# A change to a kernel

A Trainium2 kernel in raw Bass. Each change is traced through the code before it is run; then its result is given, and at the end why.

## The inputs

From the reference program:

~~~python
kernel_name = 'mk_seq_preln_d1_jaxref_r4_fa48b6'
_drawn_inputs = setup_inputs
def setup_inputs(seed: int=0):
    np.random.seed(seed)
    _w = jnp.asarray
    def _L0_attn_setup():
        import jax, jax.numpy as jnp
        import numpy as np
        H = 16
        W = 128
        NEG = -1000000000.0
        key = jax.random.key(seed)
        k1, k2 = jax.random.split(key)
        x = jax.random.normal(k1, (4, 1024, 256), dtype=jnp.float32)
        w_qkv = jax.random.normal(k2, (256, 768), dtype=jnp.float32) * 0.02
        return {'x': x, 'w_qkv': w_qkv}
    _L0_attn_in = _L0_attn_setup()
    def _L0_ffn_setup():
        import jax, jax.numpy as jnp
        import numpy as np
        ALPHA = 1.702
        LIMIT = 7.0
        K = 2
        key = jax.random.key(seed)
        ks = jax.random.split(key, 4)
        B, S, H, E, I = (1, 256, 256, 8, 256)
        return {'hidden_states': jax.random.normal(ks[0], (B, S, H), jnp.float32), 'router_weight': jax.random.normal(ks[1], (E, H), jnp.float32), 'router_bias': jnp.zeros((E,), jnp.float32), 'gate_up_proj': jax.random.normal(ks[2], (E, H, 2 * I), jnp.float32) * 0.02, 'gate_up_bias': jnp.zeros((E, 2 * I), jnp.float32), 'down_proj': jax.random.normal(ks[3], (E, I, H), jnp.float32) * 0.02, 'down_bias': jnp.zeros((E, H), jnp.float32)}
    _L0_ffn_in = _L0_ffn_setup()
    _d = {'L0_attn_x': _L0_attn_in['x'], 'L0_attn_w_qkv': _L0_attn_in['w_qkv'], 'L0_ffn_router_weight': _L0_ffn_in['router_weight'], 'L0_ffn_router_bias': _L0_ffn_in['router_bias'], 'L0_ffn_gate_up_proj': _L0_ffn_in['gate_up_proj'], 'L0_ffn_gate_up_bias': _L0_ffn_in['gate_up_bias'], 'L0_ffn_down_proj': _L0_ffn_in['down_proj'], 'L0_ffn_down_bias': _L0_ffn_in['down_bias']}
    _x0 = _d['L0_attn_x']
    _d['L0_attn_x'] = jax.random.normal(jax.random.fold_in(jax.random.key(seed), 1), (32, 512, 256), dtype=_x0.dtype)
    del _x0
    return _d
def setup_inputs(seed=0):
    import zlib
    import numpy as np
    out = dict(_drawn_inputs(seed))
    spreads = {'L0_ffn_router_bias': (0.0, 2.0),
     'L0_ffn_gate_up_bias': (0.0, 0.439),
     'L0_ffn_down_bias': (0.0, 0.1)}
    factors = {'L0_attn_w_qkv': 2.871}
    for name, (base, spread) in spreads.items():
        noise = np.random.default_rng([zlib.crc32(name.encode()), seed]).standard_normal(out[name].shape)
        drawn = base * np.exp(spread * noise) if base else spread * noise
        out[name] = jnp.asarray(drawn.astype(out[name].dtype))
    for name, factor in factors.items():
        out[name] = (out[name] * factor).astype(out[name].dtype)
    return out
~~~

## The kernel

This version passes the check below. Parts that the changes do not touch are left out, as marked.

~~~python
from contextlib import ExitStack
import concourse.bass as bass
from concourse import mybir
F32 = mybir.dt.float32
F22 = mybir.dt.float32r
BF16 = mybir.dt.bfloat16
U32 = mybir.dt.uint32
I32 = mybir.dt.int32
ALU = mybir.AluOpType
ACT = mybir.ActivationFunctionType
X = mybir.AxisListType.X
P = 128
EPS = 1e-5
HEADS = 16
HD = 16
HALF = HEADS // 2
GROUP = 4
NGROUP = HEADS // GROUP
HROW = 32
Q_PART = (0, 0, 1, 0, 2, 1)
K_PART = (0, 1, 0, 2, 0, 1)
STRIPS = len(Q_PART)
KROWS = STRIPS * HD
UNITS = 3
CROWS = 3
TOPK = 2
ALPHA = 1.702
LIMIT = 7.0
class Step:
    def __init__(self, turn, const, in_loop, n, unroll):
        self.turn, self.const, self.in_loop, self.n, self.unroll = turn, const, in_loop, n, unroll
    def back(self, d):
        if not self.in_loop and not 0 <= self.const - d < self.n:
            return None
        return Step(self.turn, self.const - d, self.in_loop, self.n, self.unroll)
    @property
    def par(self):
        return self.const % 2
    @property
    def index(self):
        return self.turn * self.unroll + self.const if self.in_loop else self.const
    def count(self, per, k=0):
        return self.value(self.unroll * per, self.const * per + k)
    def count_par(self, per, k=0, ring=2):
        return self.value(self.unroll // ring * per, self.const // ring * per + k)
    def value(self, per_turn, first):
        assert first > 0 or not self.in_loop
        return self.turn * per_turn + first if self.in_loop else first
def reach(engine, sem, value):
    if not isinstance(value, int) or value > 0:
        engine.wait_ge(sem, value)
def wait_apart(engine, sem, value, passed):
    engine.wait_ge(sem, value)
    engine.sem_inc(passed, 1)
def pipeline(engine, n, before, after, body, ahead=1, unroll=2):
    last = n - ahead
    for i in range(before):
        body(Step(0, i, False, n, unroll))
    assert (last - before) % unroll == 0 and unroll % 2 == 0
    with engine.Fori(0, (last - before) // unroll) as turn:
        for u in range(unroll):
            body(Step(turn, before + u, True, n, unroll))
    for i in range(last, n + after):
        body(Step(0, i, False, n, unroll))
# ... lines 65 to 80 left out
def ticket(step, name):
    if step.in_loop:
# ... lines 83 to 86 left out
    before = sum(len(uses_at(i, step.n)) for i in range(step.const))
    return before + uses_at(step.const, step.n).index(name)
def steps(engine, i, slot, when, does):
    shift = SHIFTS.get(engine, {})
    for at, w, name, lag, _ in SCHEDULE:
        if 2 * at + "ab".index(w) + shift.get(name, 0) == 2 * slot + "ab".index(when) and i.back(lag):
            does(name, i.back(lag))
def block_kernel(nc, x_in, w_qkv, router_w, router_b, gu_w, gu_b, dn_w, dn_b, out):
    NB, L, D = x_in.shape
    NW = L // P
    KC = D // P
    E, _, F2 = gu_w.shape
    FI = F2 // 2
    T = NB * L
    NT = T // P
    CAP = T + P
    SPARE = E * CAP
    SLOTS = TOPK * NT + E
    QK_CHUNKS = 2 * KC
    assert NW == 4 and D == 256 and HEADS * HD == D and E == 8
    x_rows = x_in.rearrange("b (n p) d -> b p n d", p=P)
    out_rows = out.rearrange("b (n p) d -> b p n d", p=P)
    parts_dram = nc.dram_tensor("qk_parts", [2, 2, 3, D, L], BF16).ap()
    x2_dram = nc.dram_tensor("x2_rows", [NB, P, NW, D], F32).ap()
    sorted_dram = nc.dram_tensor("expert_in", [SPARE + E * P, D], F32).ap()
    y_dram = nc.dram_tensor("expert_out", [SLOTS * P, D], F32).ap()
    ctx = ExitStack()
    with ctx:
        def sb(name, shape, dt=F32, where=ctx):
            return where.enter_context(nc.sbuf_tensor(name, shape, dt))
        def sem(name):
            return ctx.enter_context(nc.semaphore(name))
        ident = sb("ident", [P, P])
        ident_bf = sb("ident_bf", [P, P], BF16)
        pos_all = sb("pos_all", [P, NT * TOPK])
        ypos = sb("ypos", [P, NT * TOPK], U32)
        w_all = sb("w_all", [P, NT * TOPK])
# ... lines 124 to 127 left out
        biases_loaded = sem("biases_loaded")
        a_mem = ExitStack()
        A = lambda name, shape, dt=F32: sb(name, shape, dt, a_mem)
        wqkv = A("wqkv", [P, KC, 3 * D])
        rw = A("rw", [E, D])
        rwT = A("rwT", [P, KC, HROW])
# ... lines 134 to 138 left out
        xin = A("xin", [P, NW, D])
        xn = A("xn", [P, NW, D])
# ... lines 141 to 143 left out
        xnT = A("xnT", [P, 2, KC, L])
        parts = A("parts", [P, 3, QK_CHUNKS, L], BF16)
        resid = A("resid", [P, 2, L])
        qs = A("qs", [P, 2, HEADS, L], BF16)
        ks = A("ks", [P, 2, HEADS, L], BF16)
        vt = A("vt", [P, 2, NW, HEADS, HROW])
# ... lines 150 to 156 left out
        oT = A("oT", [P, L])
        osum = A("osum", [P, NW, GROUP])
        onorm = A("onorm", [P, 2, NW, GROUP * HD])
        x2 = A("x2", [P, 2, NW, D])
        h2 = A("h2", [P, 2, NW, D])
        h2T = A("h2T", [P, KC, L])
# ... lines 163 to 167 left out
        pick = A("pick", [P, NW, TOPK])
        onehot = A("onehot", [P, NW * TOPK, E])
        chosen = A("chosen", [P, NW, E], BF16)
        rank = A("rank", [P, NW, E])
        place = A("place", [P, NW * TOPK, E])
        posf = A("posf", [P, NW * TOPK])
        pos = A("pos", [P, 2, NW * TOPK], U32)
        ps_mem = ExitStack()
        bankA = ps_mem.enter_context(nc.psum_tensor("rowsA", [P, 512], F32))
        bankB = ps_mem.enter_context(nc.psum_tensor("rowsB", [P, 2, 512], F32))
        keysA = ps_mem.enter_context(nc.psum_tensor("keysA", [P, 512], F32))
        keysB = ps_mem.enter_context(nc.psum_tensor("keysB", [P, 2, 512], F32))
        attn = ps_mem.enter_context(nc.psum_tensor("attn", [P, 512], F32))
        bank = ps_mem.enter_context(nc.psum_tensor("shared_bank", [P, 512], F32))
        bank_bf = bank[:, :].bitcast(BF16)
# ... lines 183 to 188 stand in the diff
        x_loaded = sem("x_loaded")
        ln1_seq = sem("ln1_seq")
        ln1_rstd = sem("ln1_rstd")
        xn_ready = sem("xn_ready")
        bank_full = sem("bank_full")
        bank_free = sem("bank_free")
        hi_ready = sem("hi_ready")
        mid_ready = sem("mid_ready")
        lo_ready = sem("lo_ready")
        parts_written = [sem(f"parts_written{h}") for h in range(2)]
        stacked = [[sem(f"stacked{p}{h}") for h in range(2)] for p in range(2)]
        rows_ready = sem("rows_ready")
        max_done = sem("max_done")
        c_seq = sem("c_seq")
# ... lines 203 to 212 left out
        ln2_rstd = sem("ln2_rstd")
        h2_ready = sem("h2_ready")
        route_seq = sem("route_seq")
        route_exp = sem("route_exp")
        chosen_ready = sem("chosen_ready")
        place_seq = sem("place_seq")
        pos_ready = sem("pos_ready")
        scattered = [sem(f"scattered{p}") for p in range(2)]
        with a_mem, ps_mem:
            block = a_mem.enter_context(nc.Block())
            @block.sync
            def _(sp):
                sp.dma_start(xin[:, :, :], x_rows[0]).then_inc(x_loaded, 16)
                sp.dma_start(wqkv[:, :, :], w_qkv.rearrange("(k p) n -> p k n", p=P)).then_inc(const_loaded, 16)
# ... lines 227 to 232 stand in the diff
                    for qk in range(2):
# ... lines 234 to 239 stand in the diff
                        for s, part in enumerate(which):
                            src = parts_dram[p.par, qk, part, half * P:(half + 1) * P, :]
                            sp.dma_start(dst[s * HD:(s + 1) * HD, p.par, half * HALF:(half + 1) * HALF, :],
                                         src.rearrange("(h e) t -> e h t", e=HD)).then_inc(stacked[p.par][half], 16)
                def c_rows(b, i, half):
                    sp.wait_ge(bank_free, ticket(i, f"c{half}") + 1)
                    for c in range(CROWS):
                        n = HALF * NW
                        dst = qs[KROWS + c:KROWS + c + 1, b.par, half * HALF:(half + 1) * HALF, :]
                        sp.dma_start(dst.rearrange("o h (n t) -> o (h n) t", t=P),
                                     crow[c * n:(c + 1) * n, half, :]).then_inc(c_landed[b.par][half], 16)
                def body(i):
                    nxt, p, s, t, f = (i.back(d) for d in (-1, 0, 1, 2, 3))
                    if t:
                        if t.back(2):
                            wait_apart(sp, x2_stored[t.par], t.count_par(16), passed_sp)
                            sp.wait_ge(h2_ready, t.count(1, -1))
                        sp.dma_start(x2[:, t.par, :, :], x_rows[t.index]).then_inc(res_loaded[t.par], 16)
                        c_rows(t, i, 1)
                    if nxt:
                        sp.wait_ge(xn_ready, nxt.count(1))
                        sp.dma_start(xin[:, :, :], x_rows[nxt.index]).then_inc(x_loaded, 16)
                    if f:
                        sp.wait_ge(x2_added, f.count(NGROUP, NGROUP))
                        sp.dma_start(x2_dram[f.index], x2[:, f.par, :, :]).then_inc(x2_stored[f.par], 16)
                    if p:
                        write_parts(p, 0)
                        stack(p, 0)
                    if s:
                        c_rows(s, i, 0)
# ... lines 270 to 279 stand in the diff
                def link(ins):
                    done[0] += 1
                    ins.then_inc(pool_seq, 1)
                    pool.wait_ge(pool_seq, done[0])
                def iota(dst, pattern, channel=0):
                    link(pool.iota(dst, pattern, base=0, channel_multiplier=channel,
                                   allow_small_or_imprecise_dtypes=True))
                link(pool.memset(ident[:, :], 0.0))
                link(pool.memset(upper[:, :], 1.0))
                link(pool.memset(ones_bf[:, :], 1.0))
                link(pool.memset(half_neg[:, :], -0.5))
                iota(iota_e[:, :], [[1, E + 1]])
                iota(run[:, :], [[CAP, E]])
                iota(region[:, :], [[CAP, E + 1]])
                link(pool.affine_select(out=ident[:, :], in_=ident[:, :], compare_op=ALU.not_equal, fill=1.0, base=0,
                                        pattern=[[-1, P]], channel_multiplier=1))
                link(pool.affine_select(out=upper[:, :], in_=upper[:, :], compare_op=ALU.is_gt, fill=0.0, base=0,
                                        pattern=[[1, P]], channel_multiplier=-1))
# ... lines 298 to 305 stand in the diff
                    pool.tensor_scalar(rstd[:, which, :], mv[:, which, :, 1], EPS, None, ALU.add).then_inc(done, 1)
                    pool.wait_ge(done, b.count(2, 1))
                    pool.tensor_tensor(rstd[:, which, :], rstd[:, which, :], half_neg[:, :], ALU.pow).then_inc(done, 1)
                def split(p, i, c):
                    reach(pool, parts_written[c // 2], p.count(32))
                    wait_apart(pool, bank_free, ticket(i, f"qk{c}") + 1, passed_pool)
                    r = resid[:, c % 2, :]
                    pool.tensor_copy(parts[:, 1, c, :], r).then_inc(mid_ready, 1)
                    pool.wait_ge(mid_ready, p.count(4, c + 1))
                    pool.tensor_tensor(parts[:, 2, c, :], r, parts[:, 1, c, :], ALU.subtract).then_inc(lo_ready, 1)
                def add_heads(b, i, g):
                    pool.wait_ge(bank_free, ticket(i, f"o{g}") + 1)
                    pool.wait_ge(res_loaded[b.par], b.count_par(16, 16))
                    cols = x2[:, b.par, :, g * GROUP * HD:(g + 1) * GROUP * HD]
                    pool.tensor_tensor(cols, cols, onorm[:, g % 2, :, :], ALU.add).then_inc(x2_added, 1)
                def scatter(f):
                    wait_apart(pool, pos_ready, f.count(1, 1), passed_pool)
                    for c in range(NW * TOPK):
                        pool.indirect_dma_start(
                            sorted_dram, bass.IndirectOffsetOnAxis(pos[:, f.par, c:c + 1], 0),
# ... lines 326 to 331 stand in the diff
                            rstd_of(0, ln1_seq, ln1_rstd, b)
                        elif name == "stats2":
                            rstd_of(1, ln2_seq, ln2_rstd, b)
                        elif name[:2] == "qk":
                            split(b, i, int(name[2]))
                        elif name in ("o0", "o1", "o2", "o3"):
                            add_heads(b, i, int(name[1]))
                        elif name == "scatter":
                            scatter(b)
                    for slot in range(HEADS):
                        steps("pool", i, slot, "a", does)
                        steps("pool", i, slot, "b", does)
                pipeline(pool, NB, A_BEFORE, A_AFTER, body)
                for q in range(2):
                    pool.wait_ge(scattered[q], 16 * NW * TOPK * (NB // 2))
            @block.scalar
            def _(act):
                act.wait_ge(const_ready, 1)
                act.wait_ge(rw_turned, 1)
                act.copy(rwT[:, :, 0:E], bank[:, 0:KC * E].rearrange("p (k e) -> p k e", k=KC)).then_inc(rw_ready, 1)
                def exps(t, h):
# ... lines 353 to 357 left out
                    act.activation(dst[:, 0:WA], keysA[:, :], ACT.Exp, scale=HD ** -0.5).then_inc(exp_done, 1)
                    act.wait_ge(keys_ready, t.count(2 * HEADS, 2 * h + 2))
                    act.activation(dst[:, WA:].rearrange("p (w c) -> p w c", w=2), keysB[:, :, 0:3 * P], ACT.Exp,
                                   scale=HD ** -0.5).then_inc(exp_done, 1)
# ... lines 362 to 365 left out
                def body(i):
# ... lines 367 to 369 left out
                    def does(name, b):
                        if name in ("c0", "c1"):
                            half = int(name[1])
                            if b.back(1):
                                act.wait_ge(c_landed[1 - b.par][half], b.back(1).count_par(16 * CROWS, 16 * CROWS))
                            take(name, crow[:, half, :], bank_bf[0:CROWS * HALF * NW, 0:P])
# ... lines 376 to 379 left out
                        elif name in ("v0", "v1"):
                            w = 2 * int(name[1])
                            take(name, vt[:, b.par, w:w + 2, :, 0:HD],
# ... lines 383 to 395 left out
                    t = i.back(2)
# ... lines 397 to 401 left out
                pipeline(act, NB, A_BEFORE, A_AFTER, body)
            @block.vector
            def _(dve):
# ... lines 405 to 413 left out
                    dve.wait_ge(rs, b.count(2, 2))
                    for n in range(NW):
                        last = dve.tensor_scalar(dst(n), src(n), mv[:, which, n, 0:1], rstd[:, which, n:n + 1],
                                                 ALU.subtract, ALU.mult)
                    last.then_inc(ready, 1)
                def ln1_stats(b):
                    dve.wait_ge(x_loaded, b.count(16, 16))
                    norm(0, ln1_seq, b, lambda n: xin[:, n, :])
                def ln1_apply(b, i):
                    if i is not None:
                        dve.wait_ge(bank_full, ticket(i, "xt1") + 1)
                    dve.wait_ge(ln1_seq, b.count(2, 2))
                    apply(0, ln1_rstd, xn_ready, b, lambda n: xin[:, n, :], lambda n: xn[:, n, :])
                dve.wait_ge(const_loaded, 48)
                dve.wait_ge(const_ready, 1)
# ... lines 429 to 434 stand in the diff
                                      ALU.max, negate=True).then_inc(max_done, 1)
                    for u in range(2):
                        dve.wait_ge(rows_ready, s.count(UNITS * HEADS, UNITS * h + 2 + u))
                        dve.tensor_reduce(negmax[:, h, 1 + u:2 + u], bankB[:, u, 0:3 * P], X, ALU.max,
                                          negate=True).then_inc(max_done, 1)
                def c_parts(s, i, half):
                    before = (i, "c1") if half == 0 else (i, "c0")
                    src = negmax[:, half * HALF:(half + 1) * HALF, :].rearrange("p h n -> p (h n)")
                    dve.wait_ge(max_done, s.count(UNITS * HEADS, UNITS * HALF * (half + 1)))
                    if half == 1 or s.back(1):
                        dve.wait_ge(bank_full, ticket(*before) + 1)
                    dve.tensor_copy(cpart[:, 0, :], src).then_inc(c_seq, 1)
                    dve.wait_ge(c_seq, s.count(8, 4 * half + 1))
                    dve.tensor_tensor(crest[:, :], src, cpart[:, 0, :], ALU.subtract).then_inc(c_seq, 1)
                    dve.wait_ge(c_seq, s.count(8, 4 * half + 2))
                    dve.tensor_copy(cpart[:, 1, :], crest[:, :]).then_inc(c_seq, 1)
                    dve.wait_ge(c_seq, s.count(8, 4 * half + 3))
                    dve.tensor_tensor(cpart[:, 2, :], crest[:, :], cpart[:, 1, :], ALU.subtract).then_inc(c_seq, 1)
                def divide(b, i, g):
                    dve.wait_ge(bank_full, ticket(i, f"o{g}") + 1)
                    o = bank[:, :].rearrange("p (n h c) -> p n h c", n=NW, h=GROUP)
                    dve.reciprocal(osum[:, :, :], o[:, :, :, HD]).then_inc(osum_ready, 1)
                    dve.wait_ge(osum_ready, b.count(NGROUP, g + 1))
                    reach(dve, x2_added, b.count(NGROUP, g - 1))
                    dve.tensor_tensor(onorm[:, g % 2, :, :].rearrange("p n (h c) -> p n h c", h=GROUP), o[:, :, :, 0:HD],
                                      osum[:, :, :].unsqueeze(3).broadcast_to([P, NW, GROUP, HD]),
                                      ALU.mult).then_inc(bank_free, 1)
                def route_logits(f, i):
                    dve.wait_ge(bank_full, ticket(i, "turn") + 1)
                    dve.tensor_tensor(logit[:, :, :], bank[:, 0:P].rearrange("p (n e) -> p n e", n=NW)[:, :, 0:E],
                                      rbias[:, :].unsqueeze(1).broadcast_to([P, NW, E]), ALU.add).then_inc(bank_free, 1)
# ... lines 466 to 468 left out
                    dve.tensor_tensor(logit[:, :, :], logit[:, :, :],
                                      lsum[:, 0, :].unsqueeze(2).broadcast_to([P, NW, E]), ALU.add).then_inc(route_seq, 1)
                def route_pick(f):
# ... lines 472 to 476 left out
                    dve.tensor_tensor(score[:, :, :], score[:, :, :],
                                      lsum[:, 1, :].unsqueeze(2).broadcast_to([P, NW, E]), ALU.mult).then_inc(route_seq, 1)
# ... lines 479 to 486 left out
                    dve.tensor_copy(w_all[:, bass.ds(f.count(NW * TOPK), NW * TOPK)].rearrange("p (n s) -> p n s", s=TOPK),
                                    top[:, :, 0:TOPK])
                    dve.wait_ge(route_seq, f.count(8, 7))
                    dve.tensor_copy(pick[:, :, :], top_i[:, :, 0:TOPK]).then_inc(route_seq, 1)
                    dve.wait_ge(route_seq, f.count(8, 8))
                    dve.tensor_tensor(onehot[:, :, :], iota_e[:, 0:E].unsqueeze(1).broadcast_to([P, NW * TOPK, E]),
                                      pick[:, :, :].rearrange("p n s -> p (n s)").unsqueeze(2)
                                      .broadcast_to([P, NW * TOPK, E]), ALU.is_equal).then_inc(chosen_ready, 1)
                    dve.wait_ge(chosen_ready, f.count(2, 1))
                    oh = onehot[:, :, :].rearrange("p (n s) e -> p n s e", s=TOPK)
                    dve.tensor_tensor(chosen[:, :, :], oh[:, :, 0, :], oh[:, :, 1, :], ALU.add).then_inc(chosen_ready, 1)
                def route_rank(f, i):
                    dve.wait_ge(bank_full, ticket(i, "rank") + 1)
                    dve.tensor_tensor(rank[:, :, :], bank[:, 0:NW * E].rearrange("p (n e) -> p n e", n=NW),
                                      run[:, :].unsqueeze(1).broadcast_to([P, NW, E]), ALU.add).then_inc(place_seq, 1)
                    dve.wait_ge(place_seq, f.count(3, 1))
                    dve.tensor_tensor(run[:, :], run[:, :], bank[:, NW * E:(NW + 1) * E], ALU.add).then_inc(bank_free, 1)
                def route_place(f):
                    dve.tensor_tensor(place[:, :, :].rearrange("p (n s) e -> p n s e", s=TOPK),
                                      onehot[:, :, :].rearrange("p (n s) e -> p n s e", s=TOPK),
                                      rank[:, :, :].unsqueeze(2).broadcast_to([P, NW, TOPK, E]),
# ... lines 508 to 511 left out
                    reach(dve, scattered[f.par], f.count_par(16 * NW * TOPK))
                    dve.tensor_copy(pos_all[:, bass.ds(f.count(NW * TOPK), NW * TOPK)], posf[:, :])
                    dve.tensor_copy(pos[:, f.par, :], posf[:, :]).then_inc(pos_ready, 1)
                def body(i):
                    def does(name, b):
# ... lines 517 to 525 left out
                        elif name == "norm2":
                            reach(dve, scattered[b.par], b.count_par(16 * NW * TOPK))
# ... lines 528 to 544 left out
                    s = i.back(1)
# ... lines 546 to 550 left out
                pipeline(dve, NB, A_BEFORE, A_AFTER, body)
            @block.tensor
            def _(pe):
                pe.wait_ge(const_loaded, 48)
                pe.wait_ge(const_ready, 1)
# ... lines 556 to 559 left out
                def row_scores(s, h):
                    if h % HALF == 0:
                        half = h // HALF
                        pe.wait_ge(stacked[s.par][half], s.count_par(2 * STRIPS * 16, 2 * STRIPS * 16))
                    q, k = qs[0:KROWS, s.par, h, :], ks[0:KROWS, s.par, h, :]
# ... lines 565 to 571 left out
                def key_scores(t, h):
                    if h % HALF == 0:
                        pe.wait_ge(c_landed[t.par][h // HALF], t.count_par(16 * CROWS, 16 * CROWS))
                    q, k = qs[0:KROWS + CROWS, t.par, h, :], ks[0:KROWS + CROWS, t.par, h, :]
# ... lines 576 to 582 left out
                def weigh_values(b, g):
# ... lines 584 to 586 left out
                    for w, c0, n, q0 in plan:
                        for q in range(GROUP):
                            h = g * GROUP + q
                            last = pe.matmul(attn[q * HROW:(q + 1) * HROW, q0:q0 + n], vt[:, b.par, w, h, :],
                                             prob[:, g % 2, q, c0:c0 + n], start=(w == 0), stop=(w == NW - 1),
                                             tile_position=(0, q * HROW), skip_group_check=True)
# ... lines 593 to 597 left out
                def body(i):
                    def does(name, b):
# ... lines 600 to 609 left out
                        elif name[:2] == "qk":
                            c = int(name[2])
                            col = (c % 2) * D + (c // 2) * P
# ... lines 613 to 615 left out
                        elif name in ("v0", "v1"):
                            for n in range(2):
                                w = 2 * int(name[1]) + n
                                for k in range(KC):
                                    last = pe.matmul(bank[:, n * D:(n + 1) * D], xnT[:, b.par, k, w * P:(w + 1) * P],
                                                     wqkv[:, k, 2 * D:], start=(k == 0), stop=(k == KC - 1))
# ... lines 622 to 632 left out
                        elif name == "route":
                            for k in range(KC):
                                for n in range(NW):
                                    last = pe.matmul(bank[n * HROW:(n + 1) * HROW, 0:P], rwT[:, k, :],
                                                     h2T[:, k, n * P:(n + 1) * P], start=(k == 0), stop=(k == KC - 1),
                                                     tile_position=(0, n * HROW), skip_group_check=True)
# ... lines 639 to 648 left out
                    s, t = i.back(1), i.back(2)
# ... lines 650 to 656 left out
                pipeline(pe, NB, A_BEFORE, A_AFTER, body)
        RING = 4
        b_mem = ExitStack()
        M = lambda name, shape, dt=F32: sb(name, shape, dt, b_mem)
        wst = M("wst", [P, RING, KC * F2 + FI // P * D])
        w_hi = M("w_hi", [P, E, KC * F2 + FI // P * D], F22)
        w_lo = M("w_lo", [P, E, KC * F2 + FI // P * D], F22)
        tile_expert = M("tile_expert", [P, SLOTS], I32)
        tile_row = M("tile_row", [P, SLOTS], I32)
        bdn = M("bdn", [P, E, D])
        zeros = M("zeros", [P, D])
# ... lines 668 to 680 left out
        xt = M("xt", [P, RING, D])
        step = M("step", [P, E - 1])
        back = M("back", [P, NT * TOPK])
        hT = M("hT", [P, 2, D])
        hT_hi = M("hT_hi", [P, 2, D], F22)
        hT_lo = M("hT_lo", [P, 2, D], F22)
# ... lines 687 to 695 left out
        yt = M("yt", [P, RING, D])
# ... lines 697 to 706 left out
        padded = sem("padded")
# ... lines 708 to 727 left out
        with b_mem, pb_mem:
            block = b_mem.enter_context(nc.Block())
            def slots(engine, body):
                pipeline(engine, SLOTS, B_BEFORE, B_AFTER, body, ahead=0, unroll=RING)
            def load_expert(engine, ring, b):
                engine.reg_load(ring[b.const % RING], tile_expert[0:1, bass.ds(b.count(1), 1)])
            def expert_of(engine, ring, b):
                return engine.snap(ring[b.const % RING], min_val=0, max_val=E - 1)
            @block.sync
            def _(sp):
                gate_up = gu_w.rearrange("e (k p) f -> e p k f", p=P)
                down = dn_w.rearrange("e (k p) f -> e p k f", p=P)
                for e in range(E):
                    q = e % RING
                    if e >= RING:
                        sp.wait_ge(wlo_ready, e - RING + 1)
                    sp.dma_start(wst[:, q, 0:KC * F2].rearrange("p (k f) -> p k f", k=KC), gate_up[e])\
# ... lines 745 to 752 stand in the diff
                def body(i):
                    b, d = i.back(0), i.back(ST)
                    if b:
                        reach(sp, xT_done, b.count(1, 1 - RING))
                        q = b.const % RING
                        sp.dma_start(xt[:, q, :], sorted_dram[bass.ds(row_of(b), P), :]).then_inc(xt_loaded[q], 16)
                    if d:
                        sp.wait_ge(y_ready, d.count(1, 1))
                        q = d.const % RING
                        sp.dma_start(y_dram[bass.ds(d.count(P), P), :], yt[:, q, :]).then_inc(y_stored[q], 16)
                slots(sp, body)
                for q in range(RING):
                    sp.wait_ge(y_stored[q], 16 * (SLOTS // RING))
            @block.gpsimd
            def _(pool):
                for n, (dst, step, size, channel) in enumerate(((iota_p, 0, 1, 1), (iota_j, P, NT, 0),
                                                                 (iota_s, 1, SLOTS, 0))):
                    pool.iota(dst[:, :], [[step, size]], base=0, channel_multiplier=channel,
                              allow_small_or_imprecise_dtypes=True).then_inc(iotas_ready, 1)
# ... lines 772 to 779 stand in the diff
                                            zeros[:, :], None).then_inc(padded, 16)
                def body(i):
                    x, a = i.back(0), i.back(TURN)
                    if x:
                        pool.wait_ge(hT_ready, x.count(1, 1))
                        reach(pool, gu_done, x.count(1, -1))
                        pool.tensor_tensor(hT_lo[:, x.par, :], hT[:, x.par, :], hT_hi[:, x.par, :],
                                           ALU.subtract).then_inc(hTlo_ready, 1)
                    if a:
                        pool.wait_ge(hidT_ready, a.count(1, 1))
                        reach(pool, dn_done, a.count(1, -1))
                        pool.tensor_tensor(hidT_lo[:, a.par, :], hidT[:, a.par, :], hidT_hi[:, a.par, :],
                                           ALU.subtract).then_inc(hidTlo_ready, 1)
                slots(pool, body)
            @block.vector
            def _(dve):
                links = [0]
                def link(ins):
                    links[0] += 1
                    ins.then_inc(table_seq, 1)
                    dve.wait_ge(table_seq, links[0])
                dve.wait_ge(iotas_ready, 4)
                link(dve.tensor_scalar(padf[:, :], run[:, :], iota_p[:, 0:1], None, ALU.add))
                dve.tensor_copy(pad[:, :], padf[:, :]).then_inc(pads_ready, 1)
                link(dve.tensor_tensor(cnt[:, :], run[:, :], region[:, 0:E], ALU.subtract))
                link(dve.tensor_tensor(over[:, :, :], cnt[:, :].unsqueeze(2).broadcast_to([P, E, NT]),
                                       iota_j[:, :].unsqueeze(1).broadcast_to([P, E, NT]), ALU.is_gt))
                link(dve.tensor_reduce(tiles[:, :], over[:, :, :], X, ALU.add))
                link(dve.memset(start[:, 0:1], 0.0))
                for e in range(E):
                    link(dve.tensor_tensor(start[:, e + 1:e + 2], start[:, e:e + 1], tiles[:, e:e + 1], ALU.add))
                link(dve.tensor_tensor(cmp[:, :, 0:E], iota_s[:, :].unsqueeze(2).broadcast_to([P, SLOTS, E]),
                                       start[:, 1:].unsqueeze(1).broadcast_to([P, SLOTS, E]), ALU.is_ge))
                link(dve.tensor_reduce(eid[:, :], cmp[:, :, 0:E], X, ALU.add))
                link(dve.scalar_tensor_tensor(shift[:, :], start[:, :], -float(P), region[:, :], ALU.mult, ALU.add))
                link(dve.tensor_tensor(cmp[:, :, :], eid[:, :].unsqueeze(2).broadcast_to([P, SLOTS, E + 1]),
                                       iota_e[:, :].unsqueeze(1).broadcast_to([P, SLOTS, E + 1]), ALU.is_equal))
                link(dve.tensor_tensor(cmp[:, :, :], cmp[:, :, :],
                                       shift[:, :].unsqueeze(1).broadcast_to([P, SLOTS, E + 1]), ALU.mult))
                link(dve.tensor_reduce(rowf[:, :], cmp[:, :, :], X, ALU.add))
                link(dve.scalar_tensor_tensor(rowf[:, :], iota_s[:, :], float(P), rowf[:, :], ALU.mult, ALU.add))
                dve.tensor_copy(tile_row[:, :], rowf[:, :])
                link(dve.tensor_scalar(eid[:, :], eid[:, :], float(E - 1), None, ALU.min))
# ... lines 823 to 828 left out
                dve.wait_ge(biases_loaded, 32)
                experts = [dve.alloc_register(f"dve_expert{u}") for u in range(RING)]
                def body(i):
                    g, a, d = i.back(GU), i.back(HID), i.back(BIAS)
                    if d:
                        e = expert_of(dve, experts, d)
                        dve.wait_ge(dn_done, d.count(1, 1))
                        q = d.const % RING
                        reach(dve, y_stored[q], d.count_par(16, 0, RING))
                        dve.tensor_tensor(yt[:, q, :], psD[:, d.par, 0:D],
                                          bdn[:, bass.ds(e, 1), :].rearrange("p o f -> p (o f)"), ALU.add)\
# ... lines 840 to 847 left out
                    if g:
                        dve.wait_ge(gu_done, g.count(1, 1))
                        dve.tensor_tensor(pre[:, g.par, :], psG[:, g.par, :],
                                          bgu[:, bass.ds(e, 1), :].rearrange("p o f -> p (o f)"), ALU.add)\
# ... lines 852 to 857 left out
                    if g:
                        dve.wait_ge(pre_ready, g.count(1, 1))
                        dve.tensor_scalar(gate[:, g.par, :], pre[:, g.par, 0:FI], LIMIT, None, ALU.min)\
                            .then_inc(gate_ready, 1)
                        dve.tensor_scalar(up[:, g.par, :], pre[:, g.par, FI:], LIMIT, -LIMIT, ALU.min, ALU.max)
                slots(dve, body)
                link(dve.tensor_tensor(step[:, :], shift[:, 1:E], shift[:, 0:E - 1], ALU.subtract))
                wide = [P, NT * TOPK, E - 1]
                beyond = cmp[:, 0:NT * TOPK, 0:E - 1]
                link(dve.tensor_tensor(beyond, pos_all[:, :].unsqueeze(2).broadcast_to(wide),
                                       region[:, 1:E].unsqueeze(1).broadcast_to(wide), ALU.is_ge))
                link(dve.tensor_tensor(beyond, beyond,
                                       step[:, :].unsqueeze(1).broadcast_to(wide), ALU.mult))
                link(dve.tensor_reduce(back[:, :], beyond, X, ALU.add))
                link(dve.tensor_scalar(pos_all[:, :], pos_all[:, :], shift[:, 0:1], None, ALU.subtract))
# ... lines 873 to 879 stand in the diff
                def body(i):
                    x, g, a = i.back(0), i.back(GU), i.back(TURN)
                    if x:
                        act.wait_ge(xT_done, x.count(1, 1))
                        reach(act, hTlo_ready, x.count(1, -1))
                        act.copy(hT[:, x.par, :], psX[:, x.par, 0:D])
                        reach(act, gu_done, x.count(1, -1))
                        act.copy(hT_hi[:, x.par, :], psX[:, x.par, 0:D]).then_inc(hT_ready, 1)
                    if a:
                        act.wait_ge(turned, a.count(1, 1))
                        reach(act, hidTlo_ready, a.count(1, -1))
                        act.mul(hidT[:, a.par, :], psA[:, a.par, 0:FI], 0.5)
                        reach(act, dn_done, a.count(1, -1))
                        act.mul(hidT_hi[:, a.par, :], psA[:, a.par, 0:FI], 0.5).then_inc(hidT_ready, 1)
                    if g:
# ... lines 895 to 898 left out
                slots(act, body)
            @block.tensor
            def _(pe):
# ... lines 902 to 904 left out
                def product(dst, hi, lo, e, first, width):
                    for k in range(KC):
                        cols = slice(first + k * width, first + (k + 1) * width)
                        rhs = [w[:, bass.ds(e, 1), cols].rearrange("p o f -> p (o f)") for w in (w_hi, w_lo)]
# ... lines 909 to 913 left out
                def body(i):
                    x, g, a, d = i.back(0), i.back(GU), i.back(TURN), i.back(DN)
                    if x:
                        q = x.const % RING
# ... lines 918 to 940 left out
                    if d:
                        pe.wait_ge(hidTlo_ready, d.count(1, 1))
                        reach(pe, y_ready, d.count(1, -1))
                        last = product(psD[:, d.par, 0:D], hidT_hi[:, d.par, :], hidT_lo[:, d.par, :], e, KC * F2, D)
                        last.then_inc(dn_done, 1)
                slots(pe, body)
        c_mem = ExitStack()
        C = lambda name, shape, dt=F32: sb(name, shape, dt, c_mem)
        res = C("res", [P, 2, NW, D])
        yg = C("yg", [P, 2, NW * TOPK, D])
        posc = C("posc", [P, 2, NW * TOPK], U32)
        wc = C("wc", [P, 2, NW * TOPK])
        posc_ready = sem("posc_ready")
        gathered = [sem(f"gathered{q}") for q in range(2)]
        resc_loaded = [sem(f"resc_loaded{q}") for q in range(2)]
        wc_ready = sem("wc_ready")
        mixed = sem("mixed")
        stored = [sem(f"stored{q}") for q in range(2)]
# ... lines 959 to 972 stand in the diff
                                                bass.IndirectOffsetOnAxis(posc[:, b.par, c:c + 1], 0))\
                            .then_inc(gathered[b.par], 16)
                batches(pool, body)
            @block.sync
            def _(sp):
                def body(b):
                    reach(sp, stored[b.par], b.count_par(16))
                    sp.dma_start(res[:, b.par, :, :], x2_dram[b.index]).then_inc(resc_loaded[b.par], 16)
                batches(sp, body)
            @block.scalar
            def _(act):
                def body(b):
                    act.wait_ge(mixed, b.count(2, 2))
                    act.dma_start(out_rows[b.index], res[:, b.par, :, :]).then_inc(stored[b.par], 16)
                batches(act, body)
                for q in range(2):
# ... lines 989 to 995 stand in the diff
                    dve.wait_ge(resc_loaded[b.par], b.count_par(16, 16))
                    dve.wait_ge(gathered[b.par], b.count_par(16 * NW * TOPK, 16 * NW * TOPK))
                    for s in range(TOPK):
                        if s:
                            dve.wait_ge(mixed, b.count(2, s))
                        for n in range(NW):
                            c = n * TOPK + s
                            last = dve.scalar_tensor_tensor(res[:, b.par, n, :], yg[:, b.par, c, :],
# ... lines 1004 to 1009 stand in the diff
def kernel(**inputs):
    import numpy as _np
    import concourse.bacc as _bacc
    from concourse import mybir as _mybir
    from concourse.bass_utils import run_bass_kernel_spmd as _run
    nc = _bacc.Bacc("TRN2", target_bir_lowering=False, num_devices=1)
    arrays, args = {}, []
    for name in _INS:
        a = _np.ascontiguousarray(inputs[name])
        arrays[f"in_{name}"] = a
        args.append(nc.dram_tensor(f"in_{name}", a.shape, _mybir.dt.from_np(a.dtype), kind="ExternalInput").ap())
    shape = tuple(inputs["L0_attn_x"].shape)
    args.append(nc.dram_tensor("out_x", shape, _mybir.dt.from_np(_np.dtype("float32")), kind="ExternalOutput").ap())
    block_kernel(nc, *args)
    r = _run(nc, [arrays], core_ids=[0])
    return r.results[0]["out_x"]
~~~

## The check

Each version is built for the chip and then run in the instruction-level simulator with its race detector on. The run must end, and the outputs must be finite and agree with the reference within bounds. A version can fail by a data race, a semaphore race, a deadlock, NaN or inf, wrong values, a read of memory that it has not written, or a refusal by the build. The simulator fills memory that was never written with NaN and refuses most reads of bytes that still belong to an earlier tile.

## Change 1, to the kernel above

~~~diff
--- before.py
+++ after.py
@@ -183,6 +183,8 @@
         passed_dve, passed_pool, passed_sp = (sem(f"passed_{n}") for n in ("dve", "pool", "sp"))
         const_loaded = sem("const_loaded")
         const_ready = sem("const_ready")
+        ones_ready = [sem(f"ones_ready{q}") for q in range(2)]
+        spares_written = sem("spares_written")
         pool_seq = sem("pool_seq")
         rw_turned = sem("rw_turned")
         rw_ready = sem("rw_ready")
@@ -227,6 +229,8 @@
                 sp.dma_start(rw[:, :], router_w).then_inc(const_loaded, 16)
                 sp.dma_start(rbias[:, :], router_b.partition_broadcast(P)).then_inc(const_loaded, 16)
                 sp.dma_start(bgu[:, :, :], gu_b.partition_broadcast(P)).then_inc(biases_loaded, 16)
+                sp.dma_start(sorted_dram[SPARE:, :].rearrange("(b t) d -> b t d", t=L), x_in[0:E * P // L])\
+                    .then_inc(spares_written, 16)
                 def write_parts(p, half):
                     wait_apart(sp, lo_ready, p.count(4, 2 * half + 2), passed_sp)
                     reach(sp, stacked[p.par][half], p.count_par(2 * STRIPS * 16))
@@ -234,6 +238,8 @@
                         sp.dma_start(parts_dram[p.par, qk, :, half * P:(half + 1) * P, :].rearrange("c r t -> r c t"),
                                      parts[:, :, 2 * half + qk, :]).then_inc(parts_written[half], 16)
                 def stack(p, half):
+                    if not p.in_loop and p.const < 2 and half == 0:
+                        sp.wait_ge(ones_ready[p.par], 1)
                     wait_apart(sp, parts_written[half], p.count(32, 32), passed_sp)
                     reach(sp, keys_ready, p.count(2 * HEADS, -4 * HEADS + HEADS * (half + 1)))
                     for qk, (dst, which) in enumerate(((qs, Q_PART), (ks, K_PART))):
@@ -270,10 +276,10 @@
                     if p:
                         write_parts(p, 1)
                         stack(p, 1)
-                sp.wait_ge(const_ready, 1)
                 pipeline(sp, NB, A_BEFORE, A_AFTER, body)
                 for q in range(2):
                     sp.wait_ge(x2_stored[q], 16 * (NB // 2))
+                sp.wait_ge(spares_written, 16)
             @block.gpsimd
             def _(pool):
                 done = [0]
@@ -298,8 +304,7 @@
                 link(pool.tensor_copy(ident_bf[:, :], ident[:, :]))
                 link(pool.memset(rwT[:, :, :], 0.0))
                 link(pool.memset(vt[:, :, :, :, :], 0.0))
-                link(pool.memset(vt[:, :, :, :, HD:HD + 1], 1.0))
-                pool.memset(ks[64:P, :, :, :], 1.0).then_inc(const_ready, 1)
+                pool.memset(vt[:, :, :, :, HD:HD + 1], 1.0).then_inc(const_ready, 1)
                 pool.wait_ge(const_ready, 1)
                 def rstd_of(which, seq, done, b):
                     wait_apart(pool, seq, b.count(2, 2), passed_pool)
@@ -326,6 +331,9 @@
                             h2[:, f.par, c // TOPK, :], None).then_inc(scattered[f.par], 16)
                 first = Step(0, 0, False, NB, 2)
                 rstd_of(0, ln1_seq, ln1_rstd, first)
+                pool.wait_ge(ln1_rstd, 2)
+                pool.memset(ks[KROWS:KROWS + HROW, 1, :, :], 1.0).then_inc(ones_ready[1], 1)
+                pool.wait_ge(ones_ready[1], 1)
                 def body(i):
                     def does(name, b):
                         if name == "stats1":
@@ -429,6 +437,7 @@
                 first = Step(0, 0, False, NB, 2)
                 ln1_stats(first)
                 ln1_apply(first, None)
+                dve.memset(ks[KROWS:KROWS + HROW, 0, :, :], 1.0).then_inc(ones_ready[0], 1)
                 def row_max(s, h):
                     dve.wait_ge(rows_ready, s.count(UNITS * HEADS, UNITS * h + 1))
                     dve.tensor_reduce(negmax[:, h, 0:NW:NW - 1], bankA[:, :].rearrange("p (w c) -> p w c", w=2), X,
@@ -745,8 +754,9 @@
                         .then_inc(weights_loaded[q], 16)
                     sp.dma_start(wst[:, q, KC * F2:].rearrange("p (k f) -> p k f", k=FI // P), down[e])\
                         .then_inc(weights_loaded[q], 16)
+                sp.dma_start(bdn[:, :, :], dn_b.partition_broadcast(P)).then_inc(biases_loaded, 16)
                 sp.wait_ge(table_ready, 1)
-                sp.wait_ge(padded, 16 * (1 + E))
+                sp.wait_ge(padded, 16 * E)
                 def row_of(b):
                     return sp.value_load(tile_row[0:1, bass.ds(b.count(1), 1)], min_val=0,
                                          max_val=SPARE + (E - 1) * P)
@@ -772,8 +782,6 @@
                     pool.wait_ge(iotas_ready, n + 1)
                 pool.memset(zeros[:, :], 0.0).then_inc(iotas_ready, 1)
                 pool.wait_ge(iotas_ready, 4)
-                pool.dma_start(sorted_dram[SPARE:, :].rearrange("(e p) d -> p e d", p=P),
-                               zeros[:, :].unsqueeze(1).broadcast_to([P, E, D])).then_inc(padded, 16)
                 pool.wait_ge(pads_ready, 1)
                 for e in range(E):
                     pool.indirect_dma_start(sorted_dram, bass.IndirectOffsetOnAxis(pad[:, e:e + 1], 0),
@@ -873,7 +881,6 @@
                 link(dve.tensor_tensor(ypos[:, :], pos_all[:, :], back[:, :], ALU.subtract))
             @block.scalar
             def _(act):
-                act.dma_start(bdn[:, :, :], dn_b.partition_broadcast(P)).then_inc(biases_loaded, 16)
                 for e in range(E):
                     act.wait_ge(weights_loaded[e % RING], 32 * (e // RING + 1))
                     act.copy(w_hi[:, e, :], wst[:, e % RING, :]).then_inc(whi_ready, 1)
@@ -959,14 +966,12 @@
         with c_mem:
             block = c_mem.enter_context(nc.Block())
             def batches(engine, body):
-                pipeline(engine, NB, 2, 0, body, ahead=0)
+                pipeline(engine, NB, 3, 0, body)
             @block.gpsimd
             def _(pool):
                 def body(b):
                     if b.back(2):
                         wait_apart(pool, mixed, b.count(2, -2), passed_pool)
-                    pool.tensor_copy(posc[:, b.par, :], ypos[:, bass.ds(b.count(NW * TOPK), NW * TOPK)])\
-                        .then_inc(posc_ready, 1)
                     wait_apart(pool, posc_ready, b.count(1, 1), passed_pool)
                     for c in range(NW * TOPK):
                         pool.indirect_dma_start(yg[:, b.par, c, :], None, y_dram,
@@ -989,7 +994,12 @@
                     act.wait_ge(stored[q], 16 * (NB // 2))
             @block.vector
             def _(dve):
+                def row_numbers(b):
+                    dve.tensor_copy(posc[:, b.par, :], ypos[:, bass.ds(b.count(NW * TOPK), NW * TOPK)])\
+                        .then_inc(posc_ready, 1)
                 def body(b):
+                    if b.back(-1):
+                        row_numbers(b.back(-1))
                     dve.tensor_copy(wc[:, b.par, :], w_all[:, bass.ds(b.count(NW * TOPK), NW * TOPK)])\
                         .then_inc(wc_ready, 1)
                     dve.wait_ge(wc_ready, b.count(1, 1))
@@ -1004,6 +1014,7 @@
                                                             wc[:, b.par, c:c + 1], res[:, b.par, n, :],
                                                             ALU.mult, ALU.add)
                         last.then_inc(mixed, 1)
+                row_numbers(Step(0, 0, False, NB, 2))
                 batches(dve, body)
 _INS = ["L0_attn_x", "L0_attn_w_qkv", "L0_ffn_router_weight", "L0_ffn_router_bias", "L0_ffn_gate_up_proj",
         "L0_ffn_gate_up_bias", "L0_ffn_down_proj", "L0_ffn_down_bias"]
~~~

### Trace

1. Hunks in order.
   - New semaphores `ones_ready[0..1]` and `spares_written`.
   - SP: a DRAM to DRAM copy of `x_in[0:E * P // L]` into `sorted_dram[SPARE:]`.
   - SP `stack`: waits on `ones_ready[p.par]` for p = 0, 1, half 0.
   - SP: drops `wait_ge(const_ready, 1)` and adds an end wait on `spares_written`.
   - Pool: the memset of `ks[64:P]` goes; `const_ready` rides on the ones column of `vt`.
   - Pool and DVE: each memsets `ks[96:128]` for one parity.
   - Phase B: the `bdn` load moves from ACT to SP; the zero fill of the spare rows goes; `padded` target drops to 16 * E.
   - Phase C: `batches` uses before=3, ahead=1; the `posc` copy moves from Pool to DVE, one batch early.

2. Rows of `ks`. KROWS = 6 * 16 = 96 and HROW = 32, so the memsets cover rows 96..127. `stack` writes `dst[s * HD:(s + 1) * HD]`, rows 0..95. `row_scores` reads 0:96 and `key_scores` reads 0:99. Do rows 64..95 now lack a writer? No: s = 4 and 5 write 64..95 for every head and both parities, and PE waits for `stacked` at 2*6*16 = 192 per batch of that half. Rows 96..98 come from the two memsets. Start partition 96 with 32 partitions, bf16 in SBUF, raises no PSUM rule or alignment problem.

3. Does PE read rows 96..98 only after the memset? Parity 0: DVE increments `ones_ready[0]` on the memset; SP waits in `stack(0, 0)` at i = 0; `c_rows(s=0, half 0)` is issued at i = 1, and `key_scores` waits for `c_landed[0][0]`. SP issues these DMAs only after its wait, so their completion carries the order. Parity 1: the SP wait sits at i = 1, and `c_rows` for batch 1 is issued at i = 2. Half 1 comes later still.

4. Is the guard `not p.in_loop and p.const < 2` met for both? A_BEFORE is in a left-out line. In the loop, `x2_stored[t.par]` uses `t.count_par(16)`, where `value` asserts first > 0, hence t.const >= 2 and i.const >= 4. Also (31 - before) % 2 == 0 makes it odd, so it is at least 5. Batches 0 and 1 are both in the straight part.

5. Can the new waits block? Pool's `rstd_of` raises `ln1_rstd` to 1, then 2, so `pool.wait_ge(ln1_rstd, 2)` passes. It needs `ln1_seq` 2 from DVE, which needs `x_loaded` and `const_loaded`, issued by SP before its pipeline, and `const_ready`, which Pool raises before `rstd_of`. DVE's memset follows `ln1_apply(first, None)`, which needs only `ln1_rstd` 2. SP first meets `ones_ready[0]` after issuing those loads. There is no cycle.

6. What did the removed `const_ready` wait on SP protect? SP writes `ks`, `qs`, `xin`, `x2` and DRAM, and reads `parts`, `crow`, `x2` and DRAM. Of these only `ks` was touched by the constant memsets, and its new memsets are on disjoint partitions from the stack writes. `parts` is gated by `lo_ready`, and `crow` by `bank_free`. In Pool's chain the `vt` zero memset is linked, so the ones column is written after it. Instructions before it are linked too, so `const_ready` = 1 still covers every constant that Pool writes up to it and that ACT, DVE and PE use.

7. Spare rows. E*P = 1024 and L = 512: the destination becomes [2, 512, 256], and the source `x_in[0:2]` is [2, 512, 256], both F32 in DRAM. No cast, so the SP queue may carry it. Its 1024 rows are nowhere near 65,535 descriptors per engine. The spare rows now hold x instead of zeros. Who uses them? Slots with eid = 8: row = 128*s + SPARE - 128*start[8]. SLOTS = 264 and real tiles number at least 256, so at most 8 spare tiles are read, ending at SPARE + 1024. Their results land in `y_dram` slots beyond the real tiles, which `ypos` does not name. The data are finite normals.

8. Is the spare write ordered with its readers and other writers? SP waits for `spares_written` 16 before leaving phase A and itself issues the `xt` loads in phase B. Pool's scatters may be in flight beside it. Their rows are run values inside expert regions: CAP = T + 128, last region ends at SPARE = 8*CAP, so a token row stays below SPARE. No byte is shared. The scatter's destination operand is the whole `sorted_dram`, so a checker that took that operand's full extent would object; the Trainium skill does not say how it counts. The bytes themselves do not conflict.

9. `padded`: the remaining increments are E pad scatters of 16 each, 128 = 16 * E. Keeping 1 + E would have hung; the edited wait matches. `zeros` is still written by the fourth `iotas_ready` increment, waited at 4. Pad rows reach run + 127, at most region + T + 127, which is inside CAP.

10. `bdn` on SP. `biases_loaded` gets 16 from `bgu` and 16 from `bdn`; DVE waits for 32, which needs both. SP issues `bdn` after e = 7, whose wait is `wlo_ready` 4. Lines 823 to 828, where the low halves must be made, are left out; the Pool and ACT setup that is printed makes none, and the hidden lines stand before DVE's `wait_ge(biases_loaded, 32)`. So `wlo_ready` does not hang on `bdn`. Writing `bdn` starts in the phase B block, as before.

11. Phase C trips. last = 31, before = 3, 28/2 = 14 turns: batches 0, 1, 2, then 3..30, then 31. Turn 0: consts 3, 4; turn 13: indices 29, 30. Parity follows const because 2*turn is even. `count_par(16)` at const 3 is 16*turn + 16; batch 3 needs one prior parity-1 store, which is 16. Batch 31: 15*16 = 240, from batches 1..29. In-loop first values stay positive. `mixed` at b = 3 waits 4, the end of batch 1, the previous user of `yg[1]`.

12. `row_numbers`. DVE makes 0, then in body(b) makes b+1. The loop's last body is 30, making 31 with ds offset 13*16 + 5*8 = 248, ending at 256 = NT*TOPK. Body 31: `back(-1)` tests 32 < 32 and returns None. Total increments 32; Pool waits b+1, reaching 32. Only DVE increments `posc_ready`, in order.

13. Does row_numbers(b+1) overwrite offsets that gathers of b-1 still read? It writes posc[(b-1)%2]. DVE has already passed body(b-1)'s `wait_ge(gathered[b.par], ...)` at 128*((b-1)//2 + 1), all eight gathers. At b = 1, posc[0] is overwritten after batch 0's 128. Gathers for b+1 cannot help fill that count early: Pool first waits `mixed` 2b, which body(b-1) produces. The buffer is free when rewritten.

14. Types: `ypos` and `posc` are both U32 in SBUF. VectorE's page in the Trainium skill says integers are exact only below 2^24; the largest row number is under 264*128 = 33792. `ypos` is finished by a linked DVE instruction in phase B before the phase C block.

15. Weighing. No certain fault was found. The riskiest access is the early rewrite of `posc`, closed by DVE's earlier `gathered` wait; the new `ks` rows are closed by `ones_ready` through SP. The remaining doubt is how the detector counts the whole-tensor scatter beside the SP spare copy, and the left-out lines. The forecast is a pass.

Verdict before the run: it passes the check (chance of passing: 82 in 100).

### Result

The version passed the check.

## Why change 1 passed

A near version failed with a data race:

~~~text
RaceCondition: Serialization hazard (Pool instruction with Q7 core 6 writing SBUF partitions 96-111 then Pool instruction with Q7 core 0 writing SBUF partitions 96-111): the earlier instruction is Pool instruction #20 and engine Pool is only synchronized with Pool instructions through #19 when the current instruction issues; two Q7 cores both reading, or both writing, the same 16 SBUF partitions at the same time can corrupt data and hang the Pool engine (seen on trn2 hardware). Make the Pool engine wait for the earlier instruction's completion before it issues the current one.
Earlier instruction:
[cut]
~~~

From that version to this one:

~~~diff
--- before.py
+++ after.py
@@ -184,5 +184,5 @@
         const_loaded = sem("const_loaded")
         const_ready = sem("const_ready")
-        ones_ready = sem("ones_ready")
+        ones_ready = [sem(f"ones_ready{q}") for q in range(2)]
         spares_written = sem("spares_written")
         pool_seq = sem("pool_seq")
@@ -240,5 +240,5 @@
                 def stack(p, half):
                     if not p.in_loop and p.const < 2 and half == 0:
-                        sp.wait_ge(ones_ready, 2)
+                        sp.wait_ge(ones_ready[p.par], 1)
                     wait_apart(sp, parts_written[half], p.count(32, 32), passed_sp)
                     reach(sp, keys_ready, p.count(2 * HEADS, -4 * HEADS + HEADS * (half + 1)))
@@ -332,5 +332,7 @@
                 first = Step(0, 0, False, NB, 2)
                 rstd_of(0, ln1_seq, ln1_rstd, first)
-                pool.memset(ks[KROWS:KROWS + HROW, 1, :, :], 1.0).then_inc(ones_ready, 1)
+                pool.wait_ge(ln1_rstd, 2)
+                pool.memset(ks[KROWS:KROWS + HROW, 1, :, :], 1.0).then_inc(ones_ready[1], 1)
+                pool.wait_ge(ones_ready[1], 1)
                 def body(i):
                     def does(name, b):
@@ -436,5 +438,5 @@
                 ln1_stats(first)
                 ln1_apply(first, None)
-                dve.memset(ks[KROWS:KROWS + HROW, 0, :, :], 1.0).then_inc(ones_ready, 1)
+                dve.memset(ks[KROWS:KROWS + HROW, 0, :, :], 1.0).then_inc(ones_ready[0], 1)
                 def row_max(s, h):
                     dve.wait_ge(rows_ready, s.count(UNITS * HEADS, UNITS * h + 1))
~~~

The easiest place to break is Pool's memset of `ks[KROWS:KROWS + HROW, 1, :, :]`. KROWS is 96 and Q7 cores count from the operand's start partition, so core 0 writes partitions 96-111. In an operand starting at 0, those partitions belong to core 6. The message gives the rule: two cores must not both read, or both write, the same 16 partitions at once. The GPSIMD page adds that consecutive Pool instructions are no barrier between cores.

The near version issued the memset straight after `rstd_of`, whose last instruction is the `ALU.pow` write. Instruction #20 is likely that write: `rstd_of` waits for its add, which fits "through #19", but not for the pow. `pool.wait_ge(ln1_rstd, 2)` now orders it. `pool.wait_ge(ones_ready[1], 1)` guards the other side, before later start-0 Pool work; removing that wait alone is not run.

The semaphore split makes this wait sound. With the shared `ones_ready`, DVE's increment could satisfy a wait for 1. SP now waits for each parity's own memset.

Before the change, the start-64 memset of `ks` stood between a linked instruction and `pool.wait_ge(const_ready, 1)`, so both sides were ordered.

On a chip. No chip run of this version is shown, and a pass in the simulator leaves that open.

The trace in hindsight. No step reached the deciding risk. Step 5 treats `pool.wait_ge(ln1_rstd, 2)` only as a possible block, and step 2 checks start partition 96 without mapping cores.

Step 5, "needs only `ln1_rstd` 2": `ln1_apply` also waits for `ln1_seq` 2, already reached by then, so no cycle follows. Step 15, "The riskiest access is the early rewrite of `posc`": the near run failed at the Pool writes to 96-111.

The counts of 192, 264, 248, 240 and 33792 hold. Step 10 rested on left-out lines for `wlo_ready`. The pass shows that step 8's pair drew no report and that step 10's waits did not block, in the simulator only.

To carry over. When a Pool compute instruction with a nonzero start partition is placed among start-0 ones, map its Q7 cores from that start and, where two cores would both read, or both write, the same 16 partitions, check for a completion wait or an explicit drain on both sides; a wait on the instruction's own increment must not be one that another engine's increment can meet in its place.
